# A change to a kernel

A Trainium2 kernel in raw Bass. Each change is traced through the code before it is run; then its result is given, and at the end why.

## The inputs

From the reference program:

~~~python
kernel_name = 'mk_seq_preln_d1_jaxref_r8_4e3b61'
~~~

The reference program's inputs, by name, type and shape:

~~~text
L0_attn_in_seq: float32 [16, 256, 128]
L0_attn_t_k: float32 [128, 128]
L0_attn_t_v: float32 [128, 128]
L0_attn_t_q: float32 [128, 128]
L0_attn_W1: float32 [32, 128]
L0_attn_b1: float32 [32]
L0_attn_W2: float32 [128, 32]
L0_attn_b2: float32 [128]
L0_ffn_attn_norm_w: float32 [128]
L0_ffn_ffn_norm_w: float32 [128]
L0_ffn_qkv_w: float32 [128, 1536]
L0_ffn_qkv_b: float32 [1536]
L0_ffn_proj_w: float32 [1024, 128]
L0_ffn_proj_b: float32 [128]
L0_ffn_attn_sink: float32 [16]
L0_ffn_gate_w: float32 [128, 32]
L0_ffn_gate_b: float32 [32]
L0_ffn_W_up: float32 [32, 128, 256]
L0_ffn_W_down: float32 [32, 128, 128]
~~~

## The kernel

This version passes the check below. Parts that the changes do not touch are left out, as marked.

~~~python
from contextlib import ExitStack
import concourse.bass as bass
import concourse.mybir as mybir
F32 = mybir.dt.float32
BF16 = mybir.dt.bfloat16
I32 = mybir.dt.int32
U32 = mybir.dt.uint32
ALU = mybir.AluOpType
ACT = mybir.ActivationFunctionType
AX = mybir.AxisListType
P = 128
SEQS, TOK, D = 16, 256, 128
TPS = TOK // P
TILES = SEQS * TPS
HID = 32
LR = 0.001
GRAD_SCALE = -LR * 2.0 / (TOK * D)
HEADS, KV, DH = 16, 4, 64
PAIRS = HEADS // 2
HALF = DH // 2
QKV = (HEADS + 2 * KV) * DH
UNITS = 6
CHUNKS = 3 * TPS
EXPERTS, TOPK, DFF = 32, 4, 128
# ... lines 25 to 30 left out
WIDE = D + 3 * TOPK
# ... lines 32 to 60 left out
def program(nc, a, out):
    with ExitStack() as ctx:
# ... lines 63 to 65 left out
        m["x"] = sb("x_all", [P, TILES, D])
        m["ident"] = sb("ident_sb", [P, P])
        m["ident_bf"] = sb("ident_bf", [P, P], BF16)
        m["before"] = sb("before_bf", [P, P], BF16)
        m["ones_bf"] = sb("ones_bf", [P, P], BF16)
        m["rope"] = sb("rope_sb", [P, TPS, 2, HALF])
        m["neghalf"] = sb("neghalf", [P, TILES])
        m["norms"] = sb("norms_sb", [P, 2])
        m["gate"] = sb("gate_sb", [P, EXPERTS])
        m["bias3"] = sb("bias3_bf", [P, NB], BF16)
        m["negsink"] = sb("negsink", [P, HEADS])
        m["wup"] = sb("wup_sb", [P, EXPERTS * 2 * DFF])
        m["wdown"] = sb("wdown_sb", [P, EXPERTS * D])
# ... lines 79 to 81 left out
        m["pick_row"] = sb("pick_row", [P, TILES, TOPK])
# ... lines 83 to 85 left out
        m["ones"] = sb("ones", [P, P])
# ... lines 87 to 91 left out
        m["ys"] = nc.dram_tensor("expert_out", [SPARE + SEQS * TOK * TOPK, D], F32, kind="Internal").ap()
# ... lines 93 to 97 left out
        for n in ("cleared", "first_loaded", "fast_loaded", "x_loaded", "small_loaded", "attn_loaded", "moe_loaded", "tail_zeroed"):
# ... lines 99 to 104 left out
FIRST_LOADS, FAST_LOADS, X_LOADS, SMALL_LOADS, ATTN_LOADS, MOE_LOADS = 5, 5, 2, 9, 5, 2
NB = QKV + D + EXPERTS
NB_ROWS = 106
def loads(m):
    a, x = m["a"], m["x"]
    signals = {
# ... lines 111 to 118 left out
        "x_loaded": lambda: [
# ... lines 120 to 128 left out
        "attn_loaded": lambda: [
            (m["norms"][:], a["norms"]),
            (m["rope"][:], a["rope"].rearrange("(t p) c f -> p t c f", p=P)),
            (m["wqkv"][:], a["wqkv"]),
# ... lines 133 to 143 left out
def prepare(m):
    nc = m["nc"]
    with ExitStack() as ctx:
# ... lines 147 to 153 left out
        def _(v):
            for n in ("fast", "fast2", "b1"):
                nc.vector.memset(m[n][:], 0.0).then_inc(m["cleared"], 1)
            nc.vector.memset(m["bias3"][:], 0.0)
        @block.gpsimd
        def _(pool):
            nc.gpsimd.memset(m["zeros"][:], 0.0)
            nc.gpsimd.memset(m["neghalf"][:], -0.5)
            nc.gpsimd.memset(m["ones_bf"][:], 1.0)
            nc.gpsimd.memset(m["ones"][:], 1.0)
            nc.gpsimd.memset(m["masksum"][:], 0.0)
def layers(m):
    nc, x, ident = m["nc"], m["x"], m["ident"]
    fast, fast2, b1 = m["fast"], m["fast2"], m["b1"]
    with ExitStack() as ctx:
# ... lines 169 to 174 left out
        m["wqkv"] = sb("wqkv_sb", [P, QKV])
        m["wproj"] = sb("wproj_sb", [P, PAIRS, D])
        m["mask_f"] = sb("mask_f", [P, 2 * P])
        dkvT = sb("dkvT", [P, P])
        stats0, mv0, rstd0 = sb("stats0", [P, TILES, 6]), sb("mv0", [P, TILES, 2]), sb("rstd0", [P, TILES])
        xn, xnT = sb("xn", [P, TPS, D]), sb("xnT", [P, 2, TOK])
        zT, z = sb("zT", [P, 2, TOK]), sb("z", [P, TPS, D])
        aT, hT2 = sb("aT", [P, 2, TOK]), sb("hT2", [P, 2, TOK])
        h, r, rT = sb("h", [P, TPS, P]), sb("r", [P, TPS, D]), sb("rT", [P, TOK])
# ... lines 184 to 190 left out
        mean_all, rs_all = sb("mean_all", [P, TILES]), sb("rs_all", [P, TILES])
        rs, sq, rms = sb("rs", [P, TPS]), sb("sq", [P, TPS]), sb("rms", [P, TPS])
        hn, hT = sb("hn", [P, TPS, D]), sb("hT", [P, TOK])
# ... lines 194 to 202 left out
        xx, x2, x2sq = (sb(n, [P, TPS, D]) for n in "xx x2 x2sq".split())
# ... lines 204 to 209 left out
        gate_b = sb("gate_b", [P, EXPERTS])
        h2, slot, sent = m["h2"], m["slot"], m["sent"]
        score = [ps(f"score{i}") for i in range(3)]
        turned = [ps(f"turned{i}") for i in range(2)]
        side_q, side_f, side_g = ps("side_q"), ps("side_f"), ps("side_g")
        names = (
            "w2 folded fold_ps filled cleared part constants bias_in ready stat0 rs0 xn xT_ps xT z_ps zT a_ps aT az_ps a_tok z expo gelu tanh slope apdf sloped "
# ... lines 217 to 223 left out
        def live(k):
            return 0 <= k < SEQS
# ... lines 226 to 228 left out
        def chunk_bank(n, c):
            return score[2] if n == 2 and c % 2 == 1 else side_q
# ... lines 231 to 240 left out
        def _(sp):
            start_loads(m, sp, ["x_loaded", "small_loaded", "attn_loaded"])
            sp.wait_ge(s["part"], 5)
            for k in range(3):
                sp.dma_start(m["bias3"][k:k + 1, :], part[:, k, :]) \
                    .then_inc(s["bias_in"], 16)
# ... lines 247 to 250 left out
            sp.wait_ge(s["bias_in"], 3 * 16)
# ... lines 252 to 261 left out
        def _(pe):
            mm, tr = nc.tensor.matmul, nc.tensor.transpose
            def bias(dst, c0, c1):
                mm(dst, m["ones_bf"][:], m["bias3"][:, c0:c1], start=True, stop=False)
            def scores(n, par, u):
                A, ap, u, done = at_unit(n, par, u)
                if not live(A):
                    return
                pairs, second = unit(u)
                g2 = pairs[0] // 4
                bank = [score[(2 * u + h) % 3] for h in range(2)]
                if u == 0:
                    pe.wait_ge(s["qk_out"], A * CHUNKS + 4)
                if u == 3 or (u == 1 and A == 0):
                    pe.wait_ge(s["qk_out"], A * CHUNKS + CHUNKS)
                after(pe, s["exped"], 2 * done - 3)
                mask = m["mask2"] if second else m["mask1"]
                for h in range(2):
                    mm(bank[h][:], m["ident_bf"][:], mask[:], start=True, stop=False)
                w = TOK if second else P
                tok = slice(P, TOK) if second else slice(0, P)
                for i, p in enumerate(pairs):
                    for h in range(2):
                        rows = slice(h * DH, (h + 1) * DH)
                        ins = mm(bank[h][:, i * w:(i + 1) * w], qT[rows, ap, p, tok], kT[rows, ap, g2, 0:w],
                                 start=False, stop=(i == len(pairs) - 1))
                ins.then_inc(s["s_ps"], 1)
            def turn_probs(n, par, u, h):
                A, ap, u, done = at_unit(n, par, u)
                if not live(A):
                    return
                if h == 0:
                    after(pe, s["probT"], 2 * done - 3)
                else:
                    after(pe, s["yT"], done - 1)
                pe.wait_ge(s["normed"], 2 * done - 1 + h)
                for k in range(4):
                    ins = tr(turned[h][:, k * P:(k + 1) * P], prob[:, u % 2, h, k * P:(k + 1) * P], ident[:])
                ins.then_inc(s["t_ps"], 1)
            def values(n, par, u):
                A, ap, u, done = at_unit(n, par, u)
                if not live(A):
                    return
                pairs, second = unit(u)
                g2 = pairs[0] // 4
                pe.wait_ge(s["probT"], 2 * done)
                for i in range(len(pairs)):
                    for k in range(2 if second else 1):
                        for h in range(2):
                            g = 2 * g2 + h
                            blk = 2 * i + k if second else i
                            ins = mm(turned[1][h * DH:(h + 1) * DH, i * P:(i + 1) * P], vv[:, A % 3, k, g * DH:(g + 1) * DH],
                                     probT[:, h, blk * P:(blk + 1) * P],
                                     start=(k == 0), stop=(k == 1 or not second))
                ins.then_inc(s["y_ps"], 1)
            def x_turn(n, par):
                F = n
                if not live(F):
                    return
                after(pe, s["hT"], n - 1)
                pe.wait_ge(s["xn"], F * TPS + TPS)
                for t in range(TPS):
                    ins = tr(side_f[:, t * P:(t + 1) * P], xn[:, t, :], ident[:])
                ins.then_inc(s["xT_ps"], 1)
            def z_products(n, par):
                F, O = n, n - 1
                if not (live(F) or live(O)):
                    return
                if live(F):
                    pe.wait_ge(s["xT"], F + 1)
                    ins = mm(side_f[:, 0:TOK], m["tkT"][:], xnT[:, par, :], start=True, stop=True)
                else:
                    pe.wait_ge(s["hT"], O)
                if live(O):
                    ins = mm(side_f[:, TOK:], m["tqT"][:], xnT[:, 1 - par, :], start=True, stop=True)
                ins.then_inc(s["z_ps"], 1)
            def a_products(n, par):
                F, O = n, n - 1
                if not (live(F) or live(O)):
                    return
                pe.wait_ge(s["zT"], n + 1)
                after(pe, s["w"], 3 * n)
                if live(F):
                    ins = mm(side_f[:, 0:TOK], fast[:, 0, :], zT[:, 0, :], start=True, stop=True)
                if live(O):
                    ins = mm(side_f[:, TOK:], fast[:, 0, :], zT[:, 1, :], start=True, stop=True)
                ins.then_inc(s["a_ps"], 1)
            def z_rows(n, par):
                F = n
                if not live(F):
                    return
                pe.wait_ge(s["aT"], n + 1)
                for t in range(TPS):
                    tr(side_f[:, TOK + t * P:TOK + (t + 1) * P], zT[:, 0, t * P:(t + 1) * P], ident[:])
                for t in range(TPS):
                    ins = tr(side_f[:, t * P:(t + 1) * P], aT[:, 0, t * P:(t + 1) * P], ident[:])
                ins.then_inc(s["az_ps"], 1)
            def residual_cols(n, par):
                F = n
                if not live(F):
                    return
                pe.wait_ge(s["a_tok"], F + 1)
                pe.wait_ge(s["z"], F + 1)
                if F > 0:
                    tr(side_f[:, TOK:TOK + P], fast2[:], ident[:])
                mm(side_f[:, 0:TOK], dkvT[:], xnT[:, par, :], start=True, stop=False)
                pe.wait_ge(s["gelu"], n + 1)
                mm(side_f[:, 0:TOK], fast2[:], hT2[:, 0, :], start=False, stop=True).then_inc(s["rT_ps"], 1)
            def residual_rows(n, par):
                F = n
                if not live(F):
                    return
                pe.wait_ge(s["rT"], F + 1)
                after(pe, s["w2"], F)
                for t in range(TPS):
                    tr(side_f[:, TOK + t * P:TOK + (t + 1) * P], rT[:, t * P:(t + 1) * P], ident[:])
# ... lines 378 to 380 left out
            def hidden_grad(n, par):
# ... lines 382 to 386 left out
                for t in range(TPS):
                    ins = mm(side_f[:, t * HID:(t + 1) * HID], rT[:, t * P:(t + 1) * P], fast[:, 1, 0:HID],
                             start=True, stop=True)
                ins.then_inc(s["dh_ps"], 1)
            def output(n, par):
# ... lines 392 to 397 left out
                for t in range(TPS):
                    dst, tok = side_f[:, t * P:(t + 1) * P], slice(t * P, (t + 1) * P)
                    mm(dst, xnT[:, 1 - par, tok], m["tqT"][:], start=True, stop=False)
                    ins = mm(dst, hT2[:, 1, tok], fast2[:], start=False, stop=True)
                ins.then_inc(s["out_ps"], 1)
            def gradients(n, par):
# ... lines 404 to 409 left out
                for t in range(TPS):
                    mm(side_f[:, P:2 * P], h[:, t, :], r[:, t, :], start=(t == 0), stop=(t == TPS - 1))
                for t in range(TPS):
                    mm(side_f[:, 0:HID], z[:, t, :], da[:, t, 0:HID], start=(t == 0), stop=(t == TPS - 1))
                for t in range(TPS):
                    ins = mm(side_f[:, 2 * P:2 * P + 1], da[:, t, :], h[:, t, HID:HID + 1],
# ... lines 416 to 429 left out
            def qkv(n, par, c):
# ... lines 431 to 436 left out
                if n == 2 and c == 0:
                    pe.wait_ge(s["folded"], 4)
                dst = chunk_bank(n, c)
                after(pe, s["qk_out"], N * CHUNKS + c - (1 if n == 2 else 0))
                mm(dst[:], hT[:, t * P:(t + 1) * P], m["wqkv"][:, part * 512:(part + 1) * 512],
# ... lines 442 to 448 left out
                N = n - 2
                if not live(N):
                    return
                if c < 2:
                    pe.wait_ge(s["v_out"], N * TPS + c + 1)
                pe.wait_ge(s["added"], N * CHUNKS + c + 1)
                for k in range(2 if c < 2 else 4):
                    ins = tr(chunk_bank(n, c)[:, k * P:(k + 1) * P], t_cos[:, c % 2, k * P:(k + 1) * P], ident[:])
                ins.then_inc(s["qk_ps"], 1)
            def project(n, par, t, k):
                B = n - 4
                if not live(B):
                    return
                cols = slice(t * P, (t + 1) * P)
                if t == 1 and k == 0:
                    after(pe, s["place"], B)
                pe.wait_ge(s["yT"], B * UNITS + (2 if t else 3) + 3 * k)
                if k == 0:
                    bias(side_g[:, cols], QKV, QKV + D)
                for p in range(4 * k, 4 * k + 4):
                    ins = mm(side_g[:, cols], yT[:, par, p, cols], m["wproj"][:, p, :], start=False,
                             stop=(p == PAIRS - 1))
                ins.then_inc(s["proj_ps"], 1)
            def h2_turn(n, par):
                B = n - 4
                if not live(B):
                    return
                pe.wait_ge(s["h2"], B * TPS + TPS)
                for t in range(TPS):
                    ins = tr(side_g[:, t * P:(t + 1) * P], h2[:, par, t, 0:D], ident[:])
                ins.then_inc(s["h2_ps"], 1)
            def gate(n, par):
                B = n - 4
                if not live(B):
                    return
                pe.wait_ge(s["h2T"], B + 1)
                for t in range(TPS):
                    cols = slice(t * EXPERTS, (t + 1) * EXPERTS)
                    ins = mm(side_g[:, cols], h2T[:, t * P:(t + 1) * P], m["gate"][:], start=True, stop=True)
                ins.then_inc(s["gate_ps"], 1)
            def ranks(n, par):
                B = n - 4
                if not live(B):
                    return
                pe.wait_ge(s["picked"], B * TPS + TPS)
                for t in range(TPS):
                    cols = slice(t * EXPERTS, (t + 1) * EXPERTS)
                    mm(side_g[:, cols], m["ones_bf"][:], m["masksum"][:], start=True, stop=False)
                    if t == 1:
                        mm(side_g[:, cols], m["ones_bf"][:], picked[:, 0, :], start=False, stop=False)
                    ins = mm(side_g[:, cols], m["before"][:], picked[:, t, :], start=False, stop=True)
                ins.then_inc(s["rank_ps"], 1)
# ... lines 501 to 519 stand in the diff
                x_turn(n, par)
                chunk(n, par, 0)
                z_products(n, par)
                scores(n, par, 1)
                turn_probs(n - 1, 1 - par, 5, 0)
                idle(n, par, 0)
                turn_probs(n - 1, 1 - par, 5, 1)
                qk_turn(n, par, 0)
                idle(n, par, 1)
                project(n, par, 1, 1)
                a_products(n, par)
                chunk(n, par, 1)
                turn_probs(n, par, 0, 0)
                scores(n, par, 2)
                values(n - 1, 1 - par, 5)
                idle(n, par, 2)
                qk_turn(n, par, 1)
                project(n, par, 0, 0)
                z_rows(n, par)
                chunk(n, par, 2)
                turn_probs(n, par, 0, 1)
                project(n, par, 0, 1)
                idle(n, par, 3)
                scores(n, par, 3)
                idle(n, par, 4)
                values(n, par, 0)
                qk_turn(n, par, 2)
                turn_probs(n, par, 1, 0)
                idle(n, par, 5)
                residual_cols(n, par)
                idle(n, par, 6)
                turn_probs(n, par, 1, 1)
                chunk(n, par, 3)
                idle(n, par, 7)
                turn_probs(n, par, 2, 0)
                values(n, par, 1)
                h2_turn(n, par)
                residual_rows(n, par)
                idle(n, par, 8)
                scores(n, par, 4)
                turn_probs(n, par, 2, 1)
                qk_turn(n, par, 3)
                hidden_grad(n, par)
                gate(n, par)
                values(n, par, 2)
                idle(n, par, 9)
                chunk(n, par, 4)
                scores(n, par, 5)
                turn_probs(n, par, 3, 0)
                turn_probs(n, par, 3, 1)
                output(n, par)
                qk_turn(n, par, 4)
                values(n, par, 3)
# ... lines 573 to 585 left out
            keep_clock(8, turned[0])
# ... lines 587 to 591 left out
        def _(v):
# ... lines 593 to 597 left out
                b, w = u % 2, len(unit(u)[0])
                v.wait_ge(s["es_out"], done)
                v.wait_ge(s["exped"], 2 * done)
                V.tensor_tensor(sums[:, b, :, 0:w], sums[:, b, :, 0:w], es[:, b, :, 0:w], ALU.add).then_inc(s["den"], 1)
            def recips(n, par, u):
                A, ap, u, done = at_unit(n, par, u)
                if not live(A):
                    return
                b, w = u % 2, len(unit(u)[0])
                v.wait_ge(s["den"], done)
                V.reciprocal(rec[:, b, :, 0:w], sums[:, b, :, 0:w]).then_inc(s["rec"], 1)
            def scaled(n, par, u, h):
                A, ap, u, done = at_unit(n, par, u)
                if not live(A):
                    return
                pairs, second = unit(u)
                b, w = u % 2, len(pairs)
                v.wait_ge(s["rec"], done)
                if second:
                    for j in range(w):
                        ins = V.tensor_scalar(prob[:, b, h, j * TOK:(j + 1) * TOK], prob[:, b, h, j * TOK:(j + 1) * TOK],
                                              rec[:, b, h, j:j + 1], None, ALU.mult)
                else:
                    rows = prob[:, b, h, :].rearrange("p (j k) -> p j k", j=w)
                    ins = V.tensor_tensor(rows, rows, rec[:, b, h, :][:, :, None].broadcast_to([P, w, P]), ALU.mult)
                ins.then_inc(s["normed"], 1)
            def maxima(n, par, u):
                A, ap, u, done = at_unit(n, par, u)
                if not live(A):
                    return
                pairs, second = unit(u)
                b, w = u % 2, len(pairs)
                v.wait_ge(s["s_ps"], done)
                for h in range(2):
                    V.tensor_reduce(mx[:, b, h, 0:w], score[(2 * u + h) % 3][:].rearrange("p (j k) -> p j k", j=w), AX.X,
                                    ALU.max).then_inc(s["mx"], 1)
            def shifts(n, par, u):
                A, ap, u, done = at_unit(n, par, u)
                if not live(A):
                    return
                pairs, second = unit(u)
                b, w = u % 2, len(pairs)
                sink = sink_s[:, pairs[0] // 2] if second else sink_f[:, pairs[0] // 4]
                v.wait_ge(s["mx"], 2 * done)
                V.scalar_tensor_tensor(out=nm[:, b, :, 0:w], in0=mx[:, b, :, 0:w], scalar=-0.125, in1=sink,
                                       op0=ALU.mult, op1=ALU.min).then_inc(s["nm"], 1)
            def sinks(n, par, u):
                A, ap, u, done = at_unit(n, par, u)
                if not live(A):
                    return
                pairs, second = unit(u)
                b, w = u % 2, len(pairs)
                sink = sink_s[:, pairs[0] // 2] if second else sink_f[:, pairs[0] // 4]
# ... lines 651 to 661 stand in the diff
                                    rstd0[:, tile_of(F, t)], ALU.subtract, ALU.mult).then_inc(s["xn"], 1)
            def a_bias(n, par):
                F, O = n, n - 1
                if not (live(F) or live(O)):
                    return
                lo, hi = (0 if live(F) else TOK), (512 if live(O) else TOK)
                v.wait_ge(s["a_ps"], n + 1)
                V.tensor_scalar(aT[:].rearrange("p a t -> p (a t)")[:, lo:hi], side_f[:, lo:hi], b1[:], TINY,
                                ALU.add, ALU.add).then_inc(s["aT"], 1)
            def a_rows(n, par):
                F = n
                if not live(F):
                    return
                v.wait_ge(s["az_ps"], F + 1)
                V.tensor_copy(a_tok[:], tiles(side_f[:, 0:TOK])[:, :, 0:HID]).then_inc(s["a_tok"], 1)
                V.tensor_copy(z[:], tiles(side_f[:, TOK:2 * TOK])).then_inc(s["z"], 1)
                v.wait_ge(s["a_tok"], F + 1)
                V.scalar_tensor_tensor(out=expo[:], in0=a_tok[:], scalar=0.25, in1=a_tok[:],
                                       op0=ALU.mult, op1=ALU.mult).then_inc(s["expo"], 1)
                V.reciprocal(inv[:], a_tok[:]).then_inc(s["slope"], 1)
            def slope_pdf(n, par):
                F = n
                if not live(F):
                    return
                v.wait_ge(s["tanh"], F + 1)
                V.tensor_scalar(den[:], tanh[:], 1.0, None, ALU.add).then_inc(s["slope"], 1)
                V.tensor_scalar(num[:], tanh[:], -INV_SQRT_2PI, INV_SQRT_2PI, ALU.mult, ALU.add) \
                    .then_inc(s["slope"], 1)
                v.wait_ge(s["slope"], 6 * F + 2)
                V.reciprocal(den[:], den[:]).then_inc(s["slope"], 1)
                v.wait_ge(s["slope"], 6 * F + 3)
                V.tensor_tensor(num[:], num[:], a_tok[:], ALU.mult).then_inc(s["slope"], 1)
                v.wait_ge(s["slope"], 6 * F + 5)
                V.tensor_tensor(apdf[:], num[:], den[:], ALU.mult).then_inc(s["apdf"], 1)
            def slope_cdf(n, par):
                F = n
                if not live(F):
                    return
                v.wait_ge(s["hr_ps"], F + 1)
                V.tensor_copy(h[:, :, 0:HID + 1], tiles(side_f[:, 0:TOK])[:, :, 0:HID + 1]).then_inc(s["h"], 1)
                V.tensor_copy(r[:], tiles(side_f[:, TOK:2 * TOK])).then_inc(s["r"], 1)
                v.wait_ge(s["h"], F + 1)
                V.tensor_tensor(cdf[:], inv[:], h[:, :, 0:HID], ALU.mult).then_inc(s["slope"], 1)
                v.wait_ge(s["apdf"], F + 1)
                v.wait_ge(s["slope"], 6 * F + 6)
                V.tensor_tensor(cdf[:], cdf[:], apdf[:], ALU.add).then_inc(s["sloped"], 1)
            def hidden_grad(n, par):
                F = n
                if not live(F):
                    return
                v.wait_ge(s["sloped"], F + 1)
                v.wait_ge(s["dh_ps"], F + 1)
# ... lines 714 to 727 left out
            def normed_rows(n, par):
# ... lines 729 to 732 left out
                for t in range(TPS):
                    V.tensor_scalar(hn[:, t, :], x[:, tile_of(O, t), :].squeeze(1), mv[:, t, 0:1], rms[:, t:t + 1],
                                    ALU.subtract, ALU.mult).then_inc(s["hn"], 1)
# ... lines 736 to 764 left out
            def centred(n, par):
# ... lines 766 to 768 left out
                for t in range(TPS):
                    V.tensor_scalar(xx[:, t, :], x[:, tile_of(B, t), :].squeeze(1), mean_all[:, tile_of(B, t)],
                                    rs_all[:, tile_of(B, t)], ALU.subtract, ALU.mult).then_inc(s["xx"], 1)
# ... lines 772 to 784 left out
            def h2_rows(n, par):
# ... lines 786 to 790 left out
                for t in range(TPS):
                    V.tensor_scalar(h2[:, par, t, 0:D], x2[:, t, :], ss[:, t:t + 1], None, ALU.mult).then_inc(s["h2"], 1)
                V.tensor_copy(h2[:, par, :, D + TOPK:D + 2 * TOPK], m["pick_row"][:, bass.ds(B * TPS, TPS), :])
            def pick(n, par):
                B = n - 4
                if not live(B):
                    return
                v.wait_ge(s["gate_ps"], B + 1)
                if B == 0:
                    v.wait_ge(s["folded"], 5)
                V.tensor_tensor(glog[:], side_g[:, 0:TPS * EXPERTS].rearrange("p (t e) -> p t e", t=TPS),
                                gate_b[:, None, :].broadcast_to([P, TPS, EXPERTS]), ALU.add).then_inc(s["glog"], 1)
                v.wait_ge(s["glog"], B + 1)
                for t in range(TPS):
                    V.max(top[:, t, :], glog[:, t, :]).then_inc(s["top"], 1)
                v.wait_ge(s["top"], TPS * B + TPS)
                V.tensor_scalar(ntop[:], top[:, :, 0], -1.0, None, ALU.mult).then_inc(s["w_in"], 1)
                for t in range(TPS):
                    V.max_index(idx[:, t, :], top[:, t, :], glog[:, t, :]).then_inc(s["idx"], 1)
            def one_hot(n, par):
                B = n - 4
                if not live(B):
                    return
                v.wait_ge(s["idx"], TPS * B + TPS)
                V.tensor_copy(idxf[:], idx[:]).then_inc(s["idxf"], 1)
                v.wait_ge(s["idxf"], B + 1)
                for t in range(TPS):
                    V.tensor_tensor(hot[:, t], m["iota_e"][:, None, :].broadcast_to([P, TOPK, EXPERTS]),
                                    idxf[:, t, 0:TOPK][:, :, None].broadcast_to([P, TOPK, EXPERTS]), ALU.is_equal) \
                        .then_inc(s["hot"], 1)
                v.wait_ge(s["hot"], TPS * B + TPS)
                with nc.allow_low_precision("sums of four 0/1 values, exact in bfloat16"):
                    for t in range(TPS):
                        V.tensor_reduce(picked[:, t, :], hot[:, t].rearrange("p k e -> p e k"), AX.X, ALU.add) \
                            .then_inc(s["picked"], 1)
            def places(n, par):
                B = n - 4
                if not live(B):
                    return
                v.wait_ge(s["rank_ps"], B + 1)
                V.tensor_tensor(place[:], side_g[:, 0:TPS * EXPERTS].rearrange("p (t e) -> p t e", t=TPS),
                                m["base_e"][:, None, :].broadcast_to([P, TPS, EXPERTS]), ALU.add) \
                    .then_inc(s["place"], 1)
                v.wait_ge(s["wexp"], TPS * B + TPS)
                V.reciprocal(wrec[:], wsum[:]).then_inc(s["wrec"], 1)
            def slots(n, par):
                B = n - 4
                if not live(B):
                    return
                v.wait_ge(s["prod"], B + 1)
                slotf = h2[:, par, :, D:D + TOPK]
                V.tensor_reduce(slotf, prod[:], AX.X, ALU.add).then_inc(s["slotf"], 1)
                v.wait_ge(s["wrec"], B + 1)
                V.tensor_tensor(h2[:, par, :, D + 2 * TOPK:WIDE], wexp[:],
# ... lines 845 to 875 stand in the diff
                scaled(n - 1, 1 - par, 5, 1)
                slots(n - 1, 1 - par)
                sums_out(n, par, 0)
                maxima(n, par, 1)
# ... lines 880 to 886 stand in the diff
                a_bias(n, par)
                maxima(n, par, 2)
                shifts(n, par, 2)
                sums_out(n, par, 1)
                sinks(n, par, 2)
                recips(n, par, 1)
# ... lines 893 to 901 stand in the diff
                scaled(n, par, 2, 0)
# ... lines 903 to 920 stand in the diff
                scaled(n, par, 3, 0)
                scaled(n, par, 3, 1)
                rope(n, par, 4)
                maxima(n, par, 5)
                sums_out(n, par, 4)
                shifts(n, par, 5)
                sinks(n, par, 5)
# ... lines 928 to 941 stand in the diff
            def input_stats(first, last):
                for t in range(first, last):
                    V.bn_stats(stats0[:, t, :], x[:, t, :]).then_inc(s["stat0"], 1)
                v.wait_ge(s["stat0"], first + last)
                for t in range(first, last):
                    V.bn_aggr(mv0[:, t, :], stats0[:, t, :]).then_inc(s["stat0"], 1)
            def constants():
                v.wait_ge(m["small_loaded"], SMALL_LOADS * 16)
                src = m["bias_f"]
                for k in range(3):
                    V.tensor_copy(part[:, k, :], src[:]).then_inc(s["part"], 1)
                    if k < 2:
                        v.wait_ge(s["part"], 2 * k + 1)
                        V.tensor_tensor(rest[:, k, :], src[:], part[:, k, :], ALU.subtract).then_inc(s["part"], 1)
                        v.wait_ge(s["part"], 2 * k + 2)
                        src = rest[:, k, :]
                V.tensor_copy(m["ident_bf"][:], ident[:])
                V.tensor_copy(m["mask2"][:], m["mask_f"][:, None, :].broadcast_to([P, 2, 2 * P]))
                V.tensor_copy(m["mask1"][:], m["mask_f"][:, None, P:].broadcast_to([P, 4, P]))
                V.tensor_copy(m["before"][:], m["before_f"][:])
                V.tensor_scalar(m["base_e"][:], m["iota_e"][:], float(REGION), None, ALU.mult)
                sinks = m["negsink"][:]
                V.tensor_scalar(sink_s[:], sinks.rearrange("p (j i h) -> p j h i", j=4, i=2), -1.0, None, ALU.mult)
                V.tensor_scalar(sink_f[:], sinks.rearrange("p (g i h) -> p g h i", g=2, i=4), -1.0, None, ALU.mult) \
                    .then_inc(s["constants"], 1)
                v.wait_ge(s["constants"], 1)
            V.memset(h[:], 0.0)
            V.memset(da[:], 0.0)
            V.memset(hT2[:], 0.0).then_inc(s["cleared"], 1)
            v.wait_ge(s["cleared"], 1)
            V.memset(hT2[HID:HID + 1, :, :], 1.0).then_inc(s["ready"], 1)
            v.wait_ge(m["first_loaded"], FIRST_LOADS * 16)
            v.wait_ge(m["fast_loaded"], FAST_LOADS * 16)
            V.tensor_tensor(dkvT[:], m["tkT"][:], m["tvT"][:], ALU.subtract).then_inc(s["ready"], 1)
            input_stats(0, TPS)
            input_rows(0)
            run(iteration, 1, 1)
        @block.scalar
        def _(act):
            A_ = nc.scalar
            def sink_terms(n, par, u):
                A, ap, u, done = at_unit(n, par, u)
                if not live(A):
                    return
                b, w = u % 2, len(unit(u)[0])
                act.wait_ge(s["es_in"], done)
                A_.activation(es[:, b, :, 0:w], es[:, b, :, 0:w], ACT.Exp).then_inc(s["es_out"], 1)
            def exps(n, par, u, h):
                A, ap, u, done = at_unit(n, par, u)
                if not live(A):
                    return
                b, w = u % 2, len(unit(u)[0])
# ... lines 994 to 996 left out
                for j in range(w):
                    cols = slice(j * k, (j + 1) * k)
                    ins = A_.activation(prob[:, b, h, cols], score[(2 * u + h) % 3][:, cols], ACT.Exp, bias=nm[:, b, h, j:j + 1],
                                        scale=0.125, accum_out=sums[:, b, h, j:j + 1])
                ins.then_inc(s["exped"], 1)
            def take_probs(n, par, u, h):
# ... lines 1003 to 1007 left out
                A_.copy(probT[:, h, :], turned[h][:]).then_inc(s["probT"], 1)
            def take_y(n, par, u):
# ... lines 1010 to 1015 left out
                A_.copy(yT[:, ap, pairs[0]:pairs[0] + w, P:TOK] if second else yT[:, ap, pairs[0]:pairs[0] + w, 0:P],
                        turned[1][:, 0:w * P].rearrange("p (k t) -> p k t", k=w)).then_inc(s["yT"], 1)
# ... lines 1018 to 1061 left out
            def qk_out(n, par, c):
# ... lines 1063 to 1066 left out
                tok = slice(t * P, (t + 1) * P)
# ... lines 1068 to 1142 left out
        def _(pool):
# ... lines 1144 to 1171 left out
            def rms2(n, par):
# ... lines 1173 to 1176 left out
                g.tensor_scalar(ss[:], ss[:], 1.0 / D, EPS, ALU.mult, ALU.add).then_inc(s["rms2"], 1)
# ... lines 1178 to 1227 left out
            def input_scales(k, first, last):
                cols = slice(first, last)
                pool.wait_ge(s["stat0"], 2 * last)
                g.tensor_scalar(rstd0[:, cols], mv0[:, cols, 1], EPS, None, ALU.add).then_inc(s["rs0"], 1)
                pool.wait_ge(s["rs0"], 2 * k + 1)
                g.tensor_tensor(rstd0[:, cols], rstd0[:, cols], m["neghalf"][:, cols], ALU.pow).then_inc(s["rs0"], 1)
# ... lines 1234 to 1236 left out
            input_scales(2, 6, TILES)
            run(iteration, 1, 0)
def experts(m):
# ... lines 1240 to 1243 left out
    N = TILES // LOADS
# ... lines 1245 to 1249 left out
    with ExitStack() as ctx:
# ... lines 1251 to 1272 left out
        xT, act, hid, hidT = (sb(n, [P, 2, GROUP, D]) for n in "xT act hid hidT".split())
        yo, dest = sb("yo", [P, OUTS + 1, D]), sb("dest", [P, OUTS + 1], U32)
# ... lines 1275 to 1291 left out
        def live(g):
            return 0 <= g < GROUPS
# ... lines 1294 to 1344 left out
        def _(v):
# ... lines 1346 to 1362 left out
            step(V.tensor_tensor(begins[:], ends[:], cnt[:], ALU.subtract))
# ... lines 1364 to 1366 left out
            step(V.tensor_tensor(npair[:], edge_t[:, 0, :], edge_t[:, 1, :], ALU.subtract))
# ... lines 1368 to 1379 left out
            step(V.tensor_tensor(before_t[:], m["tile_id"][:], before_t[:], ALU.subtract))
# ... lines 1381 to 1406 left out
            V.scalar_tensor_tensor(out=row_i[:], in0=p_y[0][0:1, 0:COLS * P], scalar=float(P), in1=odd_1[:],
                                   op0=ALU.mult, op1=ALU.subtract).then_inc(s["placed"], 1)
# ... lines 1409 to 1413 left out
            V.tensor_tensor(own[:], own[:], odd[:], ALU.subtract).then_inc(s["placed"], 1)
            v.wait_ge(s["placed"], 4)
            def find(g):
                if not live(g):
                    return
                info = xt[:, g % XT, :, D:WIDE].rearrange("p j (a k) -> p j a k", k=TOPK)
# ... lines 1420 to 1423 left out
            def find_products(g):
                if not live(g):
                    return
                info = xt[:, g % XT, :, D:WIDE].rearrange("p j (a k) -> p j a k", k=TOPK)
# ... lines 1428 to 1484 left out
        def _(act_):
            A = nc.scalar
            A.activation(act[:, 0, 0, 0:COLS], m["tile_id"][:], ACT.Silu)
            def zero(g):
# ... lines 1489 to 1491 left out
                A.activation(yo[:, g * GROUP:last, :], m["zeros"][:, 0:last - g * GROUP, 0:D], ACT.Copy) \
# ... lines 1493 to 1526 left out
        def _(pe):
            mm, tr = nc.tensor.matmul, nc.tensor.transpose
            mm(p_x[:, 0:EXPERTS], m["ones_bf"][:], m["masksum"][:], start=True, stop=True) \
                .then_inc(s["cnt_ps"], 1)
            pe.wait_ge(s["planned"], 1)
            for c in range(COLS):
                for k in range(2):
                    ins = mm(p_y[0][0:1, (k * COLS + c) * P:(k * COLS + c + 1) * P], plan[:, k, c:c + 1], ident[:],
# ... lines 1535 to 1537 left out
            for c in range(COLS):
                mm(p_y[1][0:1, c * P // GROUP:(c + 1) * P // GROUP], plan[:, 2, c:c + 1], m["digits"][:],
                   start=True, stop=True)
                mm(p_y[1][0:1, (COLS + c) * P:(COLS + c + 1) * P], plan[:, 3, c:c + 1], ident[:], start=True, stop=True)
                mm(p_h[:, c * P:(c + 1) * P], m["ones"][:], diag[:, 1, c, :], start=True, stop=True)
                ins = mm(p_x[:, c * P:(c + 1) * P], m["ones"][:], diag[:, 0, c, :], start=True, stop=True)
            ins.then_inc(s["rows_ps"], 1)
            for _ in range(14):
                mm(p_up[1][:, 0:2, :], m["ones_bf"][:], m["bias3"][:, 0:512], start=True, stop=True)
# ... lines 1547 to 1558 left out
            def turn_x(g):
# ... lines 1560 to 1563 left out
                for j in range(GROUP):
                    ins = tr(p_x[:, j * P:(j + 1) * P], xt[:, g % XT, j, 0:D], ident[:])
                ins.then_inc(s["xT_ps"], 1)
            def up(g):
# ... lines 1568 to 1571 left out
                for j in range(GROUP):
                    ins = mm(p_up[g % 2][:, j, :], xT[:, g % 2, j, :],
# ... lines 1574 to 1583 left out
            def down(g):
# ... lines 1585 to 1588 left out
                for j in range(GROUP):
                    ins = mm(p_y[g % 2][:, j * P:(j + 1) * P], hidT[:, g % 2, j, :],
                             m["wdown"][:, bass.ds(expert(g, j) * D, D)], start=True, stop=True)
# ... lines 1592 to 1598 left out
def _layout(v):
# ... lines 1600 to 1603 left out
    cols = np.concatenate([h * DH + split for h in heads] + [(HEADS + g_) * DH + split for g_ in range(KV)]
                          + [np.arange((HEADS + KV) * DH, QKV)])
# ... lines 1606 to 1612 left out
    return {
        "x": g["L0_attn_in_seq"].reshape(SEQS * TOK, D),
        "tkT": g["L0_attn_t_k"].T, "tvT": g["L0_attn_t_v"].T, "tqT": g["L0_attn_t_q"].T,
        "W1T": g["L0_attn_W1"].T, "b1": g["L0_attn_b1"].reshape(HID, 1),
        "W2": g["L0_attn_W2"], "W2T": g["L0_attn_W2"].T, "b2": g["L0_attn_b2"].reshape(1, D),
        "norms": np.stack([g["L0_ffn_attn_norm_w"], g["L0_ffn_ffn_norm_w"]], 1),
        "wqkv": g["L0_ffn_qkv_w"][:, cols], "wproj": g["L0_ffn_proj_w"][rows],
        "bias": np.concatenate([g["L0_ffn_qkv_b"][cols], g["L0_ffn_proj_b"], g["L0_ffn_gate_b"]]),
# ... lines 1621 to 1632 left out
def kernel(**inputs):
# ... lines 1634 to 1640 left out
    out = nc.dram_tensor("out_x", [SEQS * TOK, D], F32, kind="ExternalOutput").ap()
    program(nc, a, out)
    r = run_bass_kernel_spmd(nc, [arrays], core_ids=[0])
    return r.results[0]["out_x"].reshape(SEQS, TOK, D)
~~~

## The check

Each version is built for the chip and then run in the instruction-level simulator with its race detector on. The run must end, and the outputs must be finite and agree with the reference within bounds. A version can fail by a data race, a semaphore race, a deadlock, NaN or inf, wrong values, a read of memory that it has not written, or a refusal by the build. The simulator fills memory that was never written with NaN and refuses most reads of bytes that still belong to an earlier tile. The race detector takes semaphore waits and drains, with what follows from them, as order. Queue order serves between TensorE's matmuls and transposes, except in the row-tile case below; on another engine it does not order a compute instruction's write after an earlier compute instruction's read, whatever the distance. It also counts as data races, when nothing orders them, two engines on one PSUM bank and 32-partition quadrant, reads included; two matmuls from different row tiles of one tiling mode into one bank and quadrant; and two Pool instructions in which different Q7 cores both read or both write the same 16 partitions, the cores being counted from each operand's start partition. A wait on an engine's compute instruction covers its earlier compute instructions. Most reads of SBUF or PSUM bytes last written under another tensor's name are refused, padding included.

## Change 1, to the kernel above

~~~diff
--- before.py
+++ after.py
@@ -501,19 +501,22 @@
             def keep_clock(count, bank):
                 for _ in range(count):
                     mm(bank[:], m["ones_bf"][:], filler[:], start=True, stop=True)
+            FOLDS = (8, 10, 11)
             def idle(n, par, u):
                 if 0 <= n < 3:
                     keep_clock(1, turned[0])
-                if n == 1 and u == 5:
-                    pe.wait_ge(s["folded"], 1)
-                    pe.wait_ge(s["bias_in"], 3 * 16)
-                    for k in range(3):
-                        cols = slice(k * 512, (k + 1) * 512)
-                        mm(score[k][:], m["ones"][:], m["wqkv"][:, cols], start=True, stop=False)
-                        mm(score[k][:], m["ones_bf"][:], m["bias3"][:, cols], start=False, stop=True) \
-                            .then_inc(s["fold_ps"], 1)
-                    mm(turned[1][:, 0:EXPERTS], m["ones_bf"][:], m["bias3"][:, QKV + D:QKV + D + EXPERTS],
-                       start=True, stop=True).then_inc(s["fold_ps"], 1)
+                if n == 1 and u in FOLDS:
+                    k = FOLDS.index(u)
+                    if k == 0:
+                        pe.wait_ge(s["folded"], 1)
+                        pe.wait_ge(s["bias_in"], 3 * 16)
+                    cols = slice(k * 512, (k + 1) * 512)
+                    mm(score[k][:], m["ones"][:], m["wqkv"][:, cols], start=True, stop=False)
+                    mm(score[k][:], m["ones_bf"][:], m["bias3"][:, cols], start=False, stop=True) \
+                        .then_inc(s["fold_ps"], 1)
+                    if k == 2:
+                        mm(turned[1][:, 0:EXPERTS], m["ones_bf"][:], m["bias3"][:, QKV + D:QKV + D + EXPERTS],
+                           start=True, stop=True).then_inc(s["fold_ps"], 1)
                 elif n == SEQS + 3:
                     keep_clock(1, score[2])
             def iteration(n, par):
@@ -651,11 +654,11 @@
                 v.wait_ge(s["nm"], done)
                 V.tensor_tensor(es[:, b, :, 0:w], nm[:, b, :, 0:w], sink, ALU.subtract).then_inc(s["es_in"], 1)
             def x_norm(n, par):
-                if live(n) and n > 0:
+                if live(n) and n > 1:
                     input_rows(n)
             def input_rows(F):
-                if F < 3:
-                    v.wait_ge(s["rs0"], 2 * F + 2)
+                if F < 4:
+                    v.wait_ge(s["rs0"], [2, 4, 4, 6][F])
                 after(v, s["xT_ps"], F)
                 for t in range(TPS):
                     V.tensor_scalar(xn[:, t, :], x[:, tile_of(F, t), :].squeeze(1), mv0[:, tile_of(F, t), 0],
@@ -845,31 +848,33 @@
                                 wrec[:, :, None].broadcast_to([P, TPS, TOPK]), ALU.mult)
                 v.wait_ge(s["slotf"], B + 1)
                 V.tensor_copy(slot[:, par].rearrange("p (t k) -> p t k", t=TPS), slotf).then_inc(s["slot"], 1)
-            def first_stats(n, par, u):
-                if n == 1 and u == 3:
+            def other_stats(n, k):
+                if n != k // 5:
+                    return
+                if k == 0:
+                    v.wait_ge(m["x_loaded"], X_LOADS * 16)
+                input_stats(4 * k + 2, min(4 * k + 6, TILES))
+            def folded_weights(k):
+                cols = slice(k * 512, (k + 1) * 512)
+                v.wait_ge(s["fold_ps"], k + 1)
+                V.scalar_tensor_tensor(out=m["wqkv"][:, cols], in0=score[k][:], scalar=1.0 / P,
+                                       in1=m["wqkv"][:, cols], op0=ALU.mult, op1=ALU.subtract).then_inc(s["folded"], 1)
+            def prepared(n, u):
+                if n == 1 and u == 0:
+                    constants()
                     v.wait_ge(m["attn_loaded"], ATTN_LOADS * 16)
                     V.tensor_scalar(m["wqkv"][:], m["wqkv"][:], m["norms"][:, 0:1], -1.0, ALU.mult, ALU.mult) \
                         .then_inc(s["folded"], 1)
-                if n == 1 and 8 <= u < 11:
-                    cols = slice((u - 8) * 512, (u - 7) * 512)
-                    v.wait_ge(s["fold_ps"], u - 7)
-                    V.scalar_tensor_tensor(out=m["wqkv"][:, cols], in0=score[u - 8][:], scalar=1.0 / P,
-                                           in1=m["wqkv"][:, cols], op0=ALU.mult, op1=ALU.subtract).then_inc(s["folded"], 1)
-                    if u == 10:
-                        v.wait_ge(s["fold_ps"], 4)
-                        V.tensor_copy(gate_b[:], turned[1][:, 0:EXPERTS]).then_inc(s["folded"], 1)
-                if n != 0:
-                    return
-                if u == 3:
-                    v.wait_ge(m["x_loaded"], X_LOADS * 16)
-                if 3 <= u < 11:
-                    input_stats(4 * u - 10, min(4 * u - 6, TILES))
-                if u == 10:
-                    constants()
+                if n == 1 and 1 <= u < 3:
+                    folded_weights(u - 1)
+                if n == 2 and u == 0:
+                    folded_weights(2)
+                    v.wait_ge(s["fold_ps"], 4)
+                    V.tensor_copy(gate_b[:], turned[1][:, 0:EXPERTS]).then_inc(s["folded"], 1)
             def iteration(n, par):
-                first_stats(n, par, 3)
                 sinks(n, par, 0)
                 x_norm(n, par)
+                prepared(n, 0)
                 recips(n - 1, 1 - par, 5)
                 scaled(n - 1, 1 - par, 5, 0)
                 rope(n, par, 0)
@@ -880,7 +885,6 @@
                 recips(n, par, 0)
                 shifts(n, par, 1)
                 scaled(n, par, 0, 0)
-                first_stats(n, par, 4)
                 sinks(n, par, 1)
                 scaled(n, par, 0, 1)
                 rope(n, par, 1)
@@ -893,9 +897,9 @@
                 centred(n, par)
                 scaled(n, par, 1, 0)
                 scaled(n, par, 1, 1)
-                first_stats(n, par, 5)
                 rope(n, par, 2)
                 a_rows(n, par)
+                other_stats(n, 0)
                 attended(n, par)
                 sums_out(n, par, 2)
                 recips(n, par, 2)
@@ -903,18 +907,23 @@
                 maxima(n, par, 3)
                 shifts(n, par, 3)
                 h2_rows(n, par)
-                first_stats(n, par, 6)
                 sinks(n, par, 3)
                 slope_pdf(n, par)
+                other_stats(n, 1)
+                other_stats(n, 5)
+                other_stats(n, 6)
+                other_stats(n, 7)
                 rope(n, par, 3)
                 scaled(n, par, 2, 1)
                 slope_cdf(n, par)
+                other_stats(n, 2)
                 maxima(n, par, 4)
                 shifts(n, par, 4)
                 sums_out(n, par, 3)
-                first_stats(n, par, 7)
                 hidden_grad(n, par)
-                first_stats(n, par, 8)
+                other_stats(n, 3)
+                other_stats(n, 4)
+                prepared(n, 1)
                 sinks(n, par, 4)
                 recips(n, par, 3)
                 pick(n, par)
@@ -928,14 +937,15 @@
                 recips(n, par, 4)
                 scaled(n, par, 4, 0)
                 output(n, par)
-                first_stats(n, par, 9)
                 scaled(n, par, 4, 1)
                 one_hot(n, par)
                 rope(n, par, 5)
                 maxima(n + 1, 1 - par, 0)
                 shifts(n + 1, 1 - par, 0)
+                if n == 0:
+                    input_rows(1)
                 update(n, par)
-                first_stats(n, par, 10)
+                prepared(n, 2)
                 normed_rows(n, par)
                 places(n, par)
                 sums_out(n, par, 5)
~~~

### Trace

1. Hunks in order.
   - PE `idle`: the fold matmuls move from `u == 5` at n=1 to u = 8, 10 and 11. Banks score[0], score[1], score[2] and turned[1]; semaphores `folded`, `bias_in`, `fold_ps`.
   - `x_norm`/`input_rows`: `x_norm` now starts at n=2, and the `rs0` waits become [2,4,4,6] for F = 0..3.
   - `first_stats` is split into `other_stats` (x, stats0, mv0, `stat0`), `folded_weights` and `prepared` (wqkv, gate_b, `constants()`).
   - DVE `iteration`: `prepared(n,0)` follows `x_norm`. The stats calls move, with k=5..7 at n=1. `prepared(n,1)` follows `hidden_grad`, `input_rows(1)` runs at the end of n=0, and `prepared(n,2)` follows `update`.

2. Fold order on PE at n=1. Idle 8 (k=0) waits `folded` >= 1 and `bias_in` >= 48, then writes score[0] with columns 0:512 and raises `fold_ps` to 1. Idle 10 writes score[1] (512:1024), giving 2. Idle 11 writes score[2] (1024:1536), giving 3, then turned[1], giving 4. QKV = 24*64 = 1536, so three slices cover it. FOLDS has a distinct index per u, so each fold runs once.

3. Can idle 8 pass? `folded` reaches 1 in DVE `prepared(1,0)`, after `constants()`. `constants()` raises `part` five times (three copies, two subtractions). SP waits `part` >= 5 and then issues three DMAs of 16 each. Apart from its own `part` and `constants` increments, DVE waits there only for `small_loaded` and `attn_loaded`, both started by SP before SP's `part` wait. No cycle arises.

4. DVE side of k=0. `prepared(1,1)` calls `folded_weights(0)`, which waits `fold_ps` >= 1. It follows DVE `hidden_grad(1)`, which waits `dh_ps`, and PE issues its `hidden_grad` after idle 8. Before idle 8, PE `residual_rows(1)` waits `rT` >= 2, `w2` and similar F-stage products, all upstream of DVE's `hidden_grad`. No cycle there.

5. DVE side of k=1. `prepared(1,2)` waits `fold_ps` >= 2 after `update(1)` and before `normed_rows(1)`. Question: could idle 10 on PE stand behind a transpose needing `hn` from `normed_rows(1)`? That would deadlock. The PE lines after `values(n, par, 3)` are left out, so the places of idle 10 and 11 are not visible. Idle 9 stands before `chunk(n, par, 4)`, and the calls run in rising order. Still to come there are the gradients, chunk 5, unit 4 and the next unit 0, which leaves room for idle 10 before the hn transposes. Nothing printed shows a cycle.

6. DVE side of k=2. `prepared(2,0)` waits `fold_ps` >= 3 and then 4, at the head of DVE iteration 2. `x_norm(2)` ahead of it waits `xT_ps` >= 2, which `x_turn(1)` gives. Idle 11 belongs to PE iteration 1. By then DVE has passed all of iteration 1, so even an idle 11 behind the hn transpose is reachable. `folded` then goes 1, 2, 3, 4, and the gate copy makes 5.

7. Who uses the folded weights? `qkv` at n=2, c=0 waits `folded` >= 4. PE before it at n=2 has only `x_turn(2)`, which needs `xn` >= 6, supplied by `x_norm(2)` ahead of `prepared(2,0)`. No cycle. At n=2, odd chunks use score[2] through `chunk_bank`; DVE's last read of score[2] is the instruction that makes `folded` 4, so the write is ordered behind the read.

8. Are score[0] and score[1] busy at n=1? Scores need `qk_out` counts from N = n-2, so they start with unit 0 of n=3, issued no earlier than the end of n=2. That is after `folded` >= 4, which also covers the DVE reads of score[0] and score[1]. While DVE reads score[0], PE writes score[1] or score[2], which are other banks.

9. turned[1] is read into gate_b at n=2. `keep_clock(1, turned[0])` at n=2 writes another bank. The next write of turned[1] is `turn_probs` h=1 at n=3, which waits `normed`; that is a later DVE increment and covers the copy. `pick` waits `folded` >= 5 at B=0 before reading gate_b.

10. wqkv on DVE: `folded_weights(k)` reads what the scaling wrote. The Trainium skill's VectorE page says program order does not make a same-engine read after write safe. The order comes through PE: scaling gives `folded` 1, PE waits on it, `fold_ps` rises, and DVE waits on that. PE's read of slice k ends before `fold_ps` k+1, so DVE's overwrite is ordered, and the slices not yet folded are disjoint from it.

11. Statistics counts. `input_stats(first,last)` starts from 2*first and waits first+last. At n=0, k = 0,1,2,3,4 run in code order over tiles 2-6, 6-10, 10-14, 14-18 and 18-22. At n=1, k = 5,6,7 run over 22-26, 26-30 and 30-32. For k=5, 44+4 = 48 = 22+26. For k=7, 60+2 = 62 = 30+32, ending at 64. `x_loaded` is waited at k=0 before any of these tiles is read.

12. `rs0` waits. Each `input_scales` adds two. Call 2 covers tiles 6 to 32 and the earlier calls reach 6, so the second gives 4. F=1 (tiles 2,3) and F=2 (4,5) need 4; F=3 (6,7) needs 6, as listed. For call 1 ending at tile 6, Pool waits `stat0` >= 12, met by `other_stats(0,0)` before `input_rows(1)` at the end of n=0. mv0 as a scalar operand is ordered through the same wait.

13. xn overwrite by the early `input_rows(1)`: `after(v, s["xT_ps"], 1)` awaits `x_turn(0)`, xn's printed reader. `xn` rises to 4, and `x_turn(1)` wants 4. `x_norm` skips n=1, so there is no double count.

14. Pool holds in `input_scales(2, 6, TILES)` until `stat0` is 64, before `run(iteration, 1, 0)`. That moment moves from the end of DVE n=0 to n=1 after `slope_pdf`. Question: does DVE need Pool's iteration 0 before then? Under the old order, F-stage work through `update(0)` ran with Pool held at this same wait, so stage F does not need it. At n=1 the O stage before `slope_pdf` is z, a and the bias, handled by PE, ACT and DVE. The norm's `rms` is needed only in `normed_rows(1)`, later. Pool's body is mostly left out, so a hidden tie cannot be excluded, but no printed line shows one.

15. Readers of `constants()` outputs. ident_bf and the masks are read by `scores` from the end of n=2, behind `folded` >= 4. `before` and base_e are read at n=4, and sinks in `shifts` from n=2. No reader stands at n=0 or early n=1. The `elif n == SEQS + 3` still runs, since `n == 1` excludes it.

16. Weighing. The riskiest new accesses are score[2] across n=1 to n=2, closed by `pe.wait_ge(s["folded"], 4)`, and the early xn write, closed by `after(v, s["xT_ps"], F)`. What stays open is the unseen place of idle 10 and Pool's later start, either of which could only show as a deadlock. The printed counts all close, so a pass is forecast.

Verdict before the run: it passes the check (chance of passing: 82 in 100).

### Result

The version failed with a data race.

~~~text
PsumBankConflict: PSUM bank conflict (core 0): PE WRITE(l_side_f) and the earlier DVE READ(l_side_f) both use PSUM bank 6, partitions 0-31, and nothing orders them: the earlier instruction is DVE instruction #75 and engine PE is only synchronized with DVE instructions through #72.
Prior Instruction I-5195 : DVE TensorScalarPtr out=[dt.float32@b1_sb_set:[[1, 128], [1, 1]]] in=[dt.float32@l_side_f_set+256:[[512, 128], [1, 1]], -0.00000006103515625, dt.float32@b1_sb_set:[[1, 128], [1, 1]]] op0=AluOpType.mult reverse0=False op1=AluOpType.add reverse1=False apply_transpose=False is_tensor_scalar_addr=False is_scalar_tensor_tensor=True is_tensor_tensor_scan=False negate_second_output=False  update:S[l_w]++1
Current Instruction I-244 :  PE Matmult wait:S[l_xn]>=4 out=[dt.float32@l_side_f_set:[[512, 128], [1, 128]]] in=[dt.float32@ident_sb_set:[[128, 128], [1, 128]], dt.float32@l_xn_set:[[256, 128], [1, 128]]] start_tensor_calc=True stop_tensor_calc=True is_transpose=True tile_size=(128, 128) tile_position=(0, 0) 
~~~

## Trying a fix

The message sets a PE transpose into `side_f[:, 0:P]`, waiting `xn` >= 4, against DVE instruction #75, the b1 update that reads `side_f` column 256 and raises `w`. PE is synchronized with DVE only through #72. `x_turn(1)` waits `xn` for F*TPS + TPS = 4, and `hT` only through `after`. Previously `input_rows(1)` ran in DVE iteration 1, behind `update(0)`, so that wait also covered update's reads. The change puts `input_rows(1)` before `update(n, par)` at n=0: `xn` reaches 4 with #75 still to come. `a_products` waits `w`, but only after `x_turn`. A repair must put the reads in `update(0)` before the `xn` increments. Swapping the two calls covers every DVE read there without a new wait; for F >= 2 `x_norm` already follows `update`.

~~~diff
--- before.py
+++ after.py
@@ -943,7 +943,7 @@
                 maxima(n + 1, 1 - par, 0)
                 shifts(n + 1, 1 - par, 0)
+                update(n, par)
                 if n == 0:
                     input_rows(1)
-                update(n, par)
                 prepared(n, 2)
                 normed_rows(n, par)
~~~

With the calls swapped, `xn` >= 4 covers the b1 update and all earlier DVE reads of `side_f`, as in the passing kernel. No count changes, and the rows still precede `constants()` in iteration 1. `input_rows(1)` needs `rs0` >= 4 and `xT_ps` >= 1, neither of which needs x_turn(1). The remaining risk is a fault the early stop hid, in the moved folds, the unseen places of idle 10 and 11, or Pool's later start; a pass remains the likelier outcome. Chance of passing: 84 in 100.

The patched version passed the check.

The pass confirms that the swap cures the fault: `xn` >= 4 again covers the DVE reads in `update(0)`. It was not run on a chip, and the moved folds and statistics were tested only together. The cause's "A repair must put the reads in `update(0)` before the `xn` increments" is too strong: any order from those reads to the transposes would do. The swap gives up only issuing the rows ahead of `update(0)`. The body of `update` is left out: the message shows the b1 read in it, and that the other gradient columns are read there too is inferred from `gradients` and from the count `3 * n` on `w`.

## Why change 1 failed

The message gives the deciding rule, and the Trainium skill's PSUM page agrees: two engines in one bank and quadrant must be ordered. Before the change, the order came from a wait meant for another buffer. A wait on an engine's compute instruction covers its earlier compute instructions, so the `xn` wait also carried the update's reads of `side_f`.

On a chip an overlap would raise the collision error, and the transposes could also overwrite gradients in columns 0:256 before DVE reads them. A chip was not run.

The trace in hindsight. Step 13 went wrong. It closed the early call with `after(v, s["xT_ps"], 1)`, which protects only the xn buffer, and noted that `x_turn(1)` "wants 4" without asking what else that count had covered.

The printed code showed otherwise: `gradients` fills `side_f[:, P:2 * P]`, `side_f[:, 0:HID]` and column `2 * P`, which `x_turn` writes next or shares a bank with, and the target `n - 1` of the `hT` wait is 0 at n=1.

Step 16 repeated the error by calling the xn write closed and leaving only a deadlock open. No step visited `side_f`. The deadlock doubts about idle 10 and Pool's later start did not come true: the patched version, with the same placement of both, passed.

To carry over. When an instruction that raises a semaphore is moved earlier on its engine, list every wait on that count and check which instructions, now behind the increment, those waits used to cover, and whether another wait still orders them; do this for every buffer and every PSUM bank and quadrant that they share with the waiting engine, and evaluate the companion waits at the first trips, where their target may be 0.
